# A change to a kernel

A Trainium2 kernel in raw Bass. Each change is traced through the code before it is run; then its result is given, and at the end why.

## The inputs

From the reference program:

~~~python
kernel_name = 'mk_sandwich_d1_jaxref_r4_687e42'
~~~

The reference program's inputs, by name, type and shape:

~~~text
L0_attn_x: float32 [8, 512, 256]
L0_attn_W_in: float32 [1088, 256]
L0_attn_dw_weight: float32 [512, 4]
L0_attn_dw_bias: float32 [512]
L0_attn_W_bc: float32 [4096, 512]
L0_attn_W_out: float32 [256, 512]
L0_attn_skip: float32 [512]
L0_attn_A_log: float32 [32, 32]
L0_attn_dt_bias: float32 [32]
L0_ffn_W1: float32 [1024, 256]
L0_ffn_b1: float32 [1024]
L0_ffn_W2: float32 [256, 1024]
L0_ffn_b2: float32 [256]
~~~

## The kernel

This version passes the check below. Parts that the changes do not touch are left out, as marked.

~~~python
from contextlib import ExitStack
import concourse.bass as bass
from concourse import mybir
F32 = mybir.dt.float32
ALU = mybir.AluOpType
ACT = mybir.ActivationFunctionType
AX = mybir.AxisListType
P = 128
B, T, D = 8, 512, 256
TT = T // P
KD = D // P
DI = 512
KI = DI // P
# ... lines 14 to 18 left out
FF = 1024
KF = FF // P
# ... lines 21 to 29 left out
    def __init__(self, ctx, nc, name, per, step=1, credited=True):
        self.sem, self.per, self.step = ctx.enter_context(nc.semaphore(name)), per, step
        self.given = per if credited else 0
    def at(self, b, item):
        return (b * self.per + self.given + item + 1) * self.step
class Own:
    def __init__(self, sem):
        self.sem, self.n = sem, 0
    def one(self):
        self.n += 1
        return 1
# ... lines 41 to 44 left out
def project(nc, a, dram):
    with ExitStack() as ctx:
        def sb(name, shape):
            return ctx.enter_context(nc.sbuf_tensor(name, shape, F32))
        def sem(name):
            return ctx.enter_context(nc.semaphore(name))
# ... lines 51 to 66 left out
        gate = sb("gate", [P, KI, T])
        svg = sb("svg", [P, KI, T])
# ... lines 69 to 82 left out
        def sig(name, per, step=1, credited=True):
# ... lines 84 to 87 left out
        const_set = sem("p_const_set")
# ... lines 89 to 114 left out
        with nc.Block() as block:
            @block.sync
            def _(sp):
# ... lines 118 to 123 left out
                with sp.Fori(0, B) as b:
# ... lines 125 to 129 left out
                    sp.dma_start(dram["gateT"][b], gate.ap()).then_inc(gate_stored.sem, gate_stored.step)
# ... lines 131 to 141 left out
                    sp.dma_start(dram["svgT"][b], svg.ap()).then_inc(svg_stored.sem, svg_stored.step)
# ... lines 143 to 196 left out
            def _(act):
# ... lines 198 to 200 left out
                act.wait_ge(const_set, 4)
# ... lines 202 to 209 left out
                def body(b, last):
# ... lines 211 to 227 left out
                    for i in range(KI):
                        act.wait_ge(tile_made.sem, tile_made.at(b, KI + i))
                        act.activation(gate[:, i, :], ps_w[(KI + i) % BANKS].ap(), ACT.Silu).then_inc(gate_ready.sem, gate_ready.step)
# ... lines 231 to 245 left out
            def _(dve):
                for s in (var_ready, xn_ready, one_ez_ready, steps_ready, conv_ready, svg_ready):
                    dve.sem_inc(s.sem, s.given * s.step)
                dve.memset(vraw.ap(), 0.0).then_inc(const_set, 1)
                dve.memset(zero.ap(), 0.0).then_inc(const_set, 1)
                dve.memset(E.ap(), 1.0).then_inc(const_set, 1)
                dve.memset(eps.ap(), LN_EPS).then_inc(const_set, 1)
                dve.wait_ge(consts_in, 96)
                dve.wait_ge(const_set, 4)
                own = Own(own_dve)
                def layernorm(b):
# ... lines 257 to 268 left out
                    for t in range(TT):
                        dve.tensor_scalar(xn[:, t, :], x[:, t, :], mv[:, t, 0:1], rstd[:, t:t + 1],
                                          ALU.subtract, ALU.mult).then_inc(xn_ready.sem, xn_ready.step)
                def convolve(b, taps_):
                    for k in taps_:
                        for i in range(KI):
# ... lines 275 to 277 left out
                            if k == 0:
                                dve.tensor_scalar(conv[:, i, :], src, taps[:, i, 0:1], dw_bias[:, i:i + 1],
                                                  ALU.mult, ALU.add).then_inc(own.sem, own.one())
                            else:
                                ins = dve.scalar_tensor_tensor(out=conv[:, i, :], in0=src, scalar=taps[:, i, k:k + 1],
                                                               in1=conv[:, i, :], op0=ALU.mult, op1=ALU.add)
# ... lines 284 to 286 left out
                def one_plus_exp(b):
# ... lines 288 to 290 left out
                    dve.tensor_scalar(w.ap(), ez.ap(), 1.0, None, ALU.add).then_inc(one_ez_ready.sem, one_ez_ready.step)
                def step_sizes(b):
# ... lines 293 to 298 left out
                    dve.tensor_tensor(dt.ap(), dt.ap(), ez.ap(), ALU.mult).then_inc(own.sem, own.one())
                    dve.wait_ge(exps_ready.sem, exps_ready.at(b, 2))
                    dve.tensor_scalar(kd.ap(), ek.ap(), 1.0, 1.0 / K_MAX, ALU.add, ALU.mult).then_inc(own.sem, own.one())
                    dve.wait_ge(own.sem, own.n)
                    dve.tensor_tensor(dt.ap(), dt.ap(), lz.ap(), ALU.mult).then_inc(own.sem, own.one())
# ... lines 304 to 307 left out
                    dve.tensor_tensor(kd.ap(), kd.ap(), dt.ap(), ALU.mult).then_inc(own.sem, own.one())
                    dve.wait_ge(own.sem, own.n)
                    dve.tensor_scalar(kd.ap(), kd.ap(), 1.0, None, ALU.add).then_inc(own.sem, own.one())
                    dve.wait_ge(own.sem, own.n)
                    for c in range(2):
                        dve.tensor_tensor_scan(E[:, c, 1:], halves(kd)[:, c, :], halves(zero)[:, c, :], 1.0,
                                               ALU.mult, ALU.add).then_inc(own.sem, own.one())
                    dve.wait_ge(own.sem, own.n)
                    dve.reciprocal(halves(e_inv), E[:, :, 1:]).then_inc(own.sem, own.one())
                    dve.tensor_tensor(halves(beta), halves(dt), E[:, :, 0:C], ALU.mult).then_inc(own.sem, own.one())
                    dve.wait_ge(own.sem, own.n)
                    dve.scalar_tensor_tensor(out=n_alpha.ap(), in0=dt.ap(), scalar=-1.0, in1=e_inv.ap(),
                                             op0=ALU.mult, op1=ALU.mult).then_inc(own.sem, own.one())
                    dve.tensor_copy(e_last.ap(), halves(e_inv)[:, :, C - 1]).then_inc(own.sem, own.one())
                    dve.wait_ge(own.sem, own.n)
                    dve.tensor_tensor(gd.ap(), n_alpha.ap(), beta.ap(), ALU.mult).then_inc(steps_ready.sem, steps_ready.step)
                def body(b, last):
# ... lines 325 to 333 left out
                    for i in range(KI):
                        dve.wait_ge(val_ready.sem, val_ready.at(b, i))
                        dve.scalar_tensor_tensor(out=svg[:, i, :], in0=val[:, i, :], scalar=skip[:, i:i + 1],
                                                 in1=gate[:, i, :], op0=ALU.mult, op1=ALU.mult).then_inc(svg_ready.sem, svg_ready.step)
# ... lines 338 to 345 left out
def mix(nc, a, dram):
# ... lines 347 to 350 left out
    with ExitStack() as ctx:
        def sb(name, shape):
            return ctx.enter_context(nc.sbuf_tensor("m_" + name, shape, F32))
        def ps(name):
            return ctx.enter_context(nc.psum_tensor("m_ps_" + name, [P, T], F32))
        def sem(name):
            return ctx.enter_context(nc.semaphore("m_" + name))
        def sig(name, per, step=1, credited=True):
# ... lines 359 to 365 left out
        one = sb("one", [P, 1])
# ... lines 367 to 403 left out
        const_set = sem("const_set")
# ... lines 405 to 421 left out
        sums_made = sig("sums_made", HG)
# ... lines 423 to 456 left out
        with nc.Block() as block:
            @block.sync
            def _(sp):
# ... lines 460 to 512 left out
                sp.wait_ge(const_set, 6)
# ... lines 514 to 551 left out
            def _(pe):
                for s in (a_made, *val_used, sums_made, scales_made, g_made, kT_made, dX_made, y_made, even_outputs):
                    pe.sem_inc(s.sem, s.given * s.step)
                pe.wait_ge(consts_in, 80)
                pe.wait_ge(const_set, 6)
# ... lines 557 to 569 left out
                def sum_squares(b, group):
# ... lines 571 to 575 left out
                    mm.then_inc(sums_made.sem, sums_made.step)
# ... lines 577 to 688 left out
            def _(act):
# ... lines 690 to 693 left out
                act.wait_ge(const_set, 6)
# ... lines 695 to 716 left out
                def evacuate(b, group, j, loads=True):
# ... lines 718 to 721 left out
                    act.wait_ge(sums_made.sem, sums_made.at(b, group - 1))
# ... lines 723 to 727 left out
                def norms(b, group):
                    act.wait_ge(sums_made.sem, sums_made.at(b, group))
# ... lines 730 to 816 left out
            def _(dve):
# ... lines 818 to 820 left out
                dve.memset(one.ap(), 1.0).then_inc(const_set, 1)
                dve.memset(scale_rows.ap(), 0.0).then_inc(const_set, 1)
                dve.memset(e_end.ap(), 1.0).then_inc(const_set, 1)
                dve.memset(factor.ap(), 1.0).then_inc(const_set, 1)
                dve.memset(ps_y.ap(), 0.0).then_inc(const_set, 1)
                dve.memset(carry.ap(), 1.0).then_inc(const_set, 1)
                own = Own(own_dve)
                dve.wait_ge(const_set, 6)
# ... lines 829 to 840 left out
                def step_psi(b, half, first, last):
                    for i in range(first, last):
# ... lines 843 to 845 left out
                        if i % 2 == 0:
                            dve.tensor_tensor(prod.ap().rearrange("p r k c -> p r (k c)"),
                                              psi[:, half, t].rearrange("p r k c -> p r (k c)"),
                                              shear[:, half, t].rearrange("p k c -> p (k c)").unsqueeze(1
                                              ).to_broadcast([P, 2, 2 * HALF * NC]), ALU.mult).then_inc(steps.sem, steps.one())
                        else:
                            ins = dve.tensor_tensor(psi[:, half, t + 1], psi[:, half, t],
                                                    prod[:, :, ::-1, :], ALU.add)
                            ins.then_inc(steps.sem, steps.one()) if t < C - 1 else ins.then_inc(stepped.sem, stepped.step)
                def step_rows(b, half, t):
                    before = steps.n
                    for row in range(2):
                        if t:
                            dve.wait_ge(steps.sem, before if row else before - 1)
                        dve.tensor_tensor(prod[:, row], psi[:, half, t, row], shear[:, half, t],
                                          ALU.mult).then_inc(steps.sem, steps.one())
                    for row in range(2):
                        dve.wait_ge(steps.sem, before + 1 + row)
                        ins = dve.tensor_tensor(psi[:, half, t + 1, row], psi[:, half, t, row],
                                                prod[:, row, ::-1, :], ALU.add)
                        ins.then_inc(steps.sem, steps.one()) if row == 0 or t < C - 1 else ins.then_inc(stepped.sem, stepped.step)
                def log_sum(b, group):
                    dve.wait_ge(log_ready.sem, log_ready.at(b, group))
                    dve.tensor_tensor_scan(det[group % 2].ap(), carry.ap().rearrange("p c t -> p (c t)"),
                                           det[group % 2].ap(), 0.0, ALU.mult, ALU.add).then_inc(sum_ready.sem, sum_ready.step)
# ... lines 871 to 877 left out
                def scales(b, group, between):
                    dve.wait_ge(compact_in.sem, compact_in.at(b, (group + 1) * NJ - 1))
                    dve.tensor_scalar(compact.ap(), compact.ap(), NORM_EPS, None, ALU.add).then_inc(own.sem, own.one())
# ... lines 881 to 886 left out
                    dve.tensor_tensor(compact.ap(), compact.ap(), factor.ap(), ALU.mult).then_inc(rows_ready.sem, rows_ready.step)
# ... lines 888 to 895 left out
                def body(b, last):
                    for group in range(HG):
# ... lines 898 to 912 left out
                        dve.tensor_tensor(r4[:, 0:2, :], r4[:, 0:2, :], ps_g[:, 0:2, :], ALU.mult).then_inc(own.sem, own.one())
# ... lines 914 to 916 left out
                        dve.tensor_tensor(r4[:, 2:4, :], r4[:, 2:4, :], ps_g[:, 2:4, :], ALU.mult).then_inc(scaled.sem, scaled.step)
# ... lines 918 to 923 left out
                        dve.tensor_tensor(by_chunk(k.ap()), over_rows_of(r4[:, 0, :]),
                                          psi_g[:, :, 0, :, 0:C], ALU.mult).then_inc(own.sem, own.one())
                        kz_made = own.n
                        advance(1)
                        dve.tensor_tensor(by_chunk(kt.ap()), over_rows_of(r4[:, 1, :]),
                                          psi_g[:, :, 1, :, 1:], ALU.mult).then_inc(own.sem, own.one())
# ... lines 930 to 933 left out
                        dve.tensor_tensor(r4[:, 2:4, :], r4[:, 2:4, :],
                                          det[s].ap().unsqueeze(1).to_broadcast([P, 2, T]), ALU.mult).then_inc(own.sem, own.one())
                        c_scaled = own.n
                        dve.wait_ge(own.sem, kx_made)
                        dve.tensor_tensor(k.ap(), k.ap(), kt.ap(), ALU.add).then_inc(k_ready.sem, k_ready.step)
# ... lines 939 to 941 left out
                        dve.tensor_tensor(by_chunk(kt.ap()), over_rows_of(r4[:, 2, :]),
                                          psi_g[:, :, 1, :, 1:], ALU.mult).then_inc(own.sem, own.one())
                        advance(1)
                        dve.tensor_tensor(by_chunk(q[s].ap())[:, ::-1], over_rows_of(r4[:, 3, :]),
                                          psi_g[:, :, 0, :, 1:], ALU.mult).then_inc(raw_used.sem, raw_used.step)
# ... lines 947 to 955 left out
                        dve.tensor_tensor(end.ap(), det_end.unsqueeze(1).to_broadcast([P, 2, NC]), e_end[:, :, group, :],
                                          ALU.mult).then_inc(own.sem, own.one())
# ... lines 958 to 960 left out
                        dve.tensor_tensor(coef.ap(), psi_g[:, ::-1, ::-1, :, C].rearrange("p r k c -> p k r c"),
                                          end.ap().unsqueeze(2).to_broadcast([P, 2, 2, NC]),
                                          ALU.mult).then_inc(coef_ready.sem, coef_ready.step)
# ... lines 964 to 970 left out
                        for c in range(NC - 1):
                            if c:
                                dve.tensor_tensor(V.ap(), dX[:, c], X[:, c - 1], ALU.add).then_inc(own.sem, own.one())
# ... lines 974 to 977 left out
                            dve.tensor_tensor(cross.ap(), coef[:, :, :, c].unsqueeze(3).to_broadcast([P, 2, 2, DH]),
                                              into.unsqueeze(1).to_broadcast([P, 2, 2, DH]), ALU.mult).then_inc(own.sem, own.one())
# ... lines 980 to 985 left out
                            if c == NC // 2:
                                for two in range(2):
                                    heads = slice(two * 2, two * 2 + 2)
                                    dve.wait_ge(g_made.sem, g_made.at(b, group))
                                    dve.tensor_tensor(g[:, heads, :].rearrange("p h (c t) -> p h c t", c=PAIRS),
                                                      ps_g[:, heads, 0:PAIRS * C].rearrange("p h (c t) -> p h c t", c=PAIRS),
                                                      causal.ap().unsqueeze(1).unsqueeze(1).to_broadcast([P, 2, PAIRS, C]),
                                                      ALU.mult).then_inc(g_ready.sem, g_ready.step)
# ... lines 994 to 1000 left out
def ffn(nc, a, dram, out):
    F32R = mybir.dt.float32r
    with ExitStack() as ctx:
        def sb(name, shape, dt=F32):
            return ctx.enter_context(nc.sbuf_tensor("f_" + name, shape, dt))
        def sem(name):
            return ctx.enter_context(nc.semaphore("f_" + name))
        def sig(name, per, step=1, credited=True):
            return Signal(ctx, nc, "f_" + name, per, step, credited)
        ident = sb("ident", [P, P])
        ones = sb("ones", [P, P])
        w_out = sb("w_out", [P, KI, D])
        w1 = sb("w1", [P, KD, FF])
        w2 = sb("w2", [P, KF, D])
# ... lines 1015 to 1017 left out
        t2 = sb("t2", [P, KF, D], F32R)
        b1 = sb("b1", [P, KF])
        b2 = sb("b2", [P, D])
        eps = sb("eps", [P, 1])
        total = sb("total", [P, 2])
        half = sb("half", [P, 2])
        nhalf = sb("nhalf", [P, 2])
        y = [sb(f"y{s}", [P, KI, T]) for s in range(2)]
        gate = [sb(f"gate{s}", [P, KI, T]) for s in range(2)]
        svg = [sb(f"svg{s}", [P, KI, T]) for s in range(2)]
        x = [sb(f"x{s}", [P, TT, D]) for s in range(2)]
        x1 = [sb(f"x1{s}", [P, TT, D]) for s in range(2)]
        proj = sb("proj", [P, TT, D])
        stats = sb("stats", [P, TT, 6])
        mv = [sb(f"mv{n}", [P, TT, 2]) for n in range(3)]
        sd = [sb(f"sd{n}", [P, TT]) for n in range(3)]
        rstd = [sb(f"rstd{n}", [P, TT]) for n in range(3)]
        on = sb("on", [P, TT, D])
        xn = sb("xn", [P, TT, D])
        xh = sb("xh", [P, KD, T], F32R)
        xl = sb("xl", [P, KD, T], F32R)
        g = sb("g", [P, KF, T])
        gh = sb("gh", [P, KF, T], F32R)
        gl = sb("gl", [P, KF, T], F32R)
        o2 = sb("o2", [P, TT, D])
        res = sb("res", [P, TT, D])
        ps_o = [ctx.enter_context(nc.psum_tensor(f"f_ps_o{k}", [P, 2, D], F32)) for k in range(2)]
        ps_x = [ctx.enter_context(nc.psum_tensor(f"f_ps_x{k}", [P, T], F32)) for k in range(KD)]
        ps_h = [ctx.enter_context(nc.psum_tensor(f"f_ps_h{k}", [P, T], F32)) for k in range(2)]
        ps_2 = [ctx.enter_context(nc.psum_tensor(f"f_ps_2{k}", [P, 2, D], F32)) for k in range(2)]
        consts_in = sem("consts_in")
        weights_in = sem("weights_in")
        const_set = sem("const_set")
        sums_made = sem("sums_made")
        ternary_ready = sem("ternary_ready")
        x_in = [sig(f"x_in{s}", 1, 16) for s in range(2)]
        y_in = [sig(f"y_in{s}", 3, 16) for s in range(2)]
        gated = sig("gated", 1)
        proj_made = sig("proj_made", 1)
        proj_ready = sig("proj_ready", 2)
        proj_used = sig("proj_used", 1)
        x1_ready = sig("x1_ready", 1)
        var_ready = sig("var_ready", 2)
        sd_ready = sig("sd_ready", 2)
        var2_ready = sig("var2_ready", 1)
        sd2_ready = sig("sd2_ready", 1)
        xn_ready = sig("xn_ready", 1)
        xT_made = sig("xT_made", 1)
        xh_ready = sig("xh_ready", KD)
        xl_ready = sig("xl_ready", KD)
        h_made = sig("h_made", KF)
        g_ready = sig("g_ready", KF)
        gh_ready = sig("gh_ready", KF)
        gl_ready = sig("gl_ready", KF)
        o2_made = sig("o2_made", 1)
        o2_ready = sig("o2_ready", 1)
        res_ready = sig("res_ready", 1)
        res_stored = sig("res_stored", 1, 16)
        own_dve, own_pool = sem("own_dve"), sem("own_pool")
        def rows(eng, body):
            for s in range(2):
                body(s, s, 0, 3)
            with eng.Fori(1, B // 2 - 1) as i:
                for s in range(2):
                    body(i * 2 + s, s, i, 3)
            for s in range(2):
                body(B - 2 + s, s, B // 2 - 1, 1 - s)
        with nc.Block() as block:
            @block.sync
            def _(sp):
                for dst, src in ((ident, a["ident"]), (b1, a["b1"])):
                    sp.dma_start(dst.ap(), src).then_inc(consts_in, 16)
                sp.dma_start(b2.ap(), a["b2"].to_broadcast([P, D])).then_inc(consts_in, 16)
                for s in (*x_in, *y_in):
                    sp.sem_inc(s.sem, s.given * s.step)
                def load_gates(b, s):
                    for dst, name in ((gate, "gateT"), (svg, "svgT")):
                        sp.dma_start(dst[s].ap(), dram[name][b]).then_inc(y_in[s].sem, y_in[s].step)
                def load_y(b, s):
                    src = dram["yT"][b].rearrange("g c t -> (g c) t").rearrange("(k p) t -> p k t", p=P)
# ... lines 1098 to 1109 stand in the diff
                    for s in range(2):
                        sp.wait_ge(gated.sem, gated.at(i * 2 + s, 0))
                        load_gates(i * 2 + s + 2, s)
                        sp.wait_ge(proj_made.sem, proj_made.at(i * 2 + s, 0))
                        load_y(i * 2 + s + 2, s)
                        sp.wait_ge(x1_ready.sem, x1_ready.at(i * 2 + s, 0))
                        load_x(i * 2 + s + 2, s)
            @block.gpsimd
            def _(pool):
# ... lines 1119 to 1125 stand in the diff
                    pool.wait_ge(own.sem, own.n)
                    pool.sem_clear(own.sem)
                    own.n = 0
                rows(pool, body)
            @block.tensor
            def _(pe):
                for s in (proj_made, xT_made, h_made, o2_made):
                    pe.sem_inc(s.sem, s.given * s.step)
                pe.wait_ge(consts_in, 64)
                def project_out(b, s, t):
                    if t == 0:
                        pe.wait_ge(gated.sem, gated.at(b, 0))
                        pe.wait_ge(proj_ready.sem, proj_ready.at(b, -1))
                    for k in range(KI):
                        mm = pe.matmul(ps_o[t // 2][:, t % 2, :], y[s][:, k, t * P:(t + 1) * P], w_out[:, k, :],
                                       start=(k == 0), stop=(k == KI - 1), skip_group_check=True)
                    if t == TT - 1:
                        mm.then_inc(proj_made.sem, proj_made.step)
                def transpose_xn(b):
                    pe.wait_ge(xn_ready.sem, xn_ready.at(b, 0))
                    pe.wait_ge(xl_ready.sem, xl_ready.at(b, -1))
                    for k in range(KD):
# ... lines 1148 to 1158 stand in the diff
                pe.wait_ge(ternary_ready, 2)
                def body(b, s, i, left):
                    pe.wait_ge(xl_ready.sem, xl_ready.at(b, KD - 1))
                    for f in range(KF):
                        pe.wait_ge(g_ready.sem, g_ready.at(b, f - 2))
                        for k in range(KD):
                            for part in (xh, xl):
                                mm = pe.matmul(ps_h[f % 2].ap(), t1[:, k, f * P:(f + 1) * P], part[:, k, :],
                                               start=(k == 0 and part is xh), stop=(k == KD - 1 and part is xl))
                        mm.then_inc(h_made.sem, h_made.step)
                    if left > 1:
                        for t in range(TT):
                            project_out(b + 2, s, t)
                    if left:
                        transpose_xn(b + 1)
                    pe.wait_ge(gl_ready.sem, gl_ready.at(b, KF - 1))
                    pe.wait_ge(o2_ready.sem, o2_ready.at(b, -1))
                    for t in range(TT):
                        for f in range(KF):
                            for part in (gh, gl):
                                mm = pe.matmul(ps_2[t // 2][:, t % 2, :], part[:, f, t * P:(t + 1) * P], t2[:, f, :],
                                               start=(f == 0 and part is gh), stop=(f == KF - 1 and part is gl),
                                               skip_group_check=True)
                    mm.then_inc(o2_made.sem, o2_made.step)
                rows(pe, body)
            @block.scalar
            def _(act):
                for s in (sd_ready, sd2_ready, proj_ready, xh_ready, g_ready, gh_ready, res_stored):
                    act.sem_inc(s.sem, s.given * s.step)
                act.wait_ge(consts_in, 64)
                act.wait_ge(const_set, 4)
                def deviation(b, n):
                    act.wait_ge(var_ready.sem, var_ready.at(b, n))
                    act.activation(sd[n].ap(), mv[n][:, :, 1], ACT.Sqrt, bias=eps.ap()).then_inc(sd_ready.sem, sd_ready.step)
                def copy_projection(b):
                    act.wait_ge(proj_made.sem, proj_made.at(b, 0))
                    act.wait_ge(proj_used.sem, proj_used.at(b, -1))
                    for n in range(2):
                        act.activation(proj[:, 2 * n:2 * n + 2, :], ps_o[n].ap(), ACT.Copy).then_inc(proj_ready.sem, proj_ready.step)
                def high_part(b):
                    act.wait_ge(xT_made.sem, xT_made.at(b, 0))
                    act.wait_ge(h_made.sem, h_made.at(b, -1))
                    for k in range(KD):
                        act.activation(xh[:, k, :], ps_x[k].ap(), ACT.Copy).then_inc(xh_ready.sem, xh_ready.step)
                def store(b):
                    act.wait_ge(res_ready.sem, res_ready.at(b, 0))
                    act.dma_start(out[b].rearrange("(t p) d -> p t d", p=P), res.ap()).then_inc(res_stored.sem, res_stored.step)
                copy_projection(0)
                deviation(0, 0)
                deviation(0, 1)
                copy_projection(1)
                high_part(0)
                deviation(1, 0)
                def body(b, s, i, left):
                    act.wait_ge(o2_made.sem, o2_made.at(b, -1))
                    for f in range(KF):
                        act.wait_ge(h_made.sem, h_made.at(b, f))
                        act.wait_ge(gl_ready.sem, gl_ready.at(b - 1, f))
                        act.activation(g[:, f, :], ps_h[f % 2].ap(), ACT.Gelu, bias=b1[:, f:f + 1]).then_inc(g_ready.sem, g_ready.step)
                        act.wait_ge(g_ready.sem, g_ready.at(b, f))
                        act.activation(gh[:, f, :], g[:, f, :], ACT.Copy).then_inc(gh_ready.sem, gh_ready.step)
                    if not (isinstance(b, int) and b == 0):
                        store(b - 1)
                    if left:
                        deviation(b + 1, 1)
                    if left > 1:
                        copy_projection(b + 2)
                    if left:
                        high_part(b + 1)
                    if left > 1:
                        deviation(b + 2, 0)
                    act.wait_ge(var2_ready.sem, var2_ready.at(b, 0))
                    act.activation(sd[2].ap(), mv[2][:, :, 1], ACT.Sqrt, bias=eps.ap()).then_inc(sd2_ready.sem, sd2_ready.step)
                rows(act, body)
                store(B - 1)
                act.wait_ge(res_stored.sem, res_stored.at(B - 1, 0))
            @block.vector
            def _(dve):
                for s in (var_ready, var2_ready, proj_used, x1_ready, xn_ready, xl_ready, gl_ready, o2_ready, res_ready):
                    dve.sem_inc(s.sem, s.given * s.step)
                own = Own(own_dve)
                dve.memset(ones.ap(), 1.0).then_inc(const_set, 1)
                dve.memset(eps.ap(), LN_EPS).then_inc(const_set, 1)
                def moments(src, n, signal):
                    for t in range(TT):
                        dve.bn_stats(stats[:, t, :], src(t)).then_inc(own.sem, own.one())
                    dve.wait_ge(own.sem, own.n)
                    for t in range(TT):
                        ins = dve.bn_aggr(mv[n][:, t, :], stats[:, t, :])
                        ins.then_inc(own.sem, own.one()) if t < TT - 1 else ins.then_inc(signal.sem, signal.step)
                def normalise(dst, src, n, count=None):
                    for t in range(TT):
                        ins = dve.tensor_scalar(dst[:, t, :], src(t), mv[n][:, t, 0:1], rstd[n][:, t:t + 1],
                                                ALU.subtract, ALU.mult)
                        ins.then_inc(own.sem, own.one()) if count is None or t < TT - 1 else ins.then_inc(count.sem, count.step)
                def projection_moments(b):
                    dve.wait_ge(proj_ready.sem, proj_ready.at(b, 1))
                    moments(lambda t: proj[:, t, :], 0, var_ready)
                def first_residual(b, s, i):
                    dve.wait_ge(sd_ready.sem, sd_ready.at(b, 0))
                    dve.reciprocal(rstd[0].ap(), sd[0].ap()).then_inc(own.sem, own.one())
                    dve.wait_ge(own.sem, own.n)
                    normalise(on, lambda t: proj[:, t, :], 0, proj_used)
                    dve.wait_ge(own.sem, own.n)
                    dve.wait_ge(proj_used.sem, proj_used.at(b, 0))
                    dve.wait_ge(x_in[s].sem, x_in[s].at(i, 0))
                    dve.tensor_tensor(x1[s].ap(), x[s].ap(), on.ap(), ALU.add).then_inc(x1_ready.sem, x1_ready.step)
                    dve.wait_ge(x1_ready.sem, x1_ready.at(b, 0))
                    moments(lambda t: x1[s][:, t, :], 1, var_ready)
                def second_norm(b, s):
                    dve.wait_ge(sd_ready.sem, sd_ready.at(b, 1))
                    dve.reciprocal(rstd[1].ap(), sd[1].ap()).then_inc(own.sem, own.one())
                    dve.wait_ge(own.sem, own.n)
                    dve.wait_ge(xT_made.sem, xT_made.at(b, -1))
                    normalise(xn, lambda t: x1[s][:, t, :], 1, xn_ready)
                def low_part(b):
                    dve.wait_ge(h_made.sem, h_made.at(b, -1))
                    for k in range(KD):
                        dve.wait_ge(xh_ready.sem, xh_ready.at(b, k))
                        dve.tensor_tensor(xl[:, k, :], ps_x[k].ap(), xh[:, k, :].bitcast(F32), ALU.subtract).then_inc(xl_ready.sem, xl_ready.step)
                dve.wait_ge(weights_in, 32)
                flat = [w.ap().rearrange("p k o -> p (k o)") for w in (w1, w2)]
                for n in range(2):
                    dve.tensor_reduce(total[:, n:n + 1], flat[n], AX.X, ALU.add,
                                      apply_absolute_value=True).then_inc(const_set, 1)
                dve.wait_ge(sums_made, 1)
                dve.tensor_scalar(half.ap(), ps_h[0][:, 0:2], 1.0 / (D * FF), NORM_EPS, ALU.mult, ALU.max).then_inc(own.sem, own.one())
                dve.wait_ge(own.sem, own.n)
                dve.tensor_scalar(nhalf.ap(), half.ap(), -0.5, None, ALU.mult).then_inc(own.sem, own.one())
                dve.wait_ge(own.sem, own.n)
                dve.tensor_scalar(half.ap(), half.ap(), 0.5, None, ALU.mult).then_inc(own.sem, own.one())
                dve.wait_ge(own.sem, own.n)
                for n, (w, tern) in enumerate(((flat[0], t1), (flat[1], t2))):
                    dve.tensor_scalar(above.ap(), w, half[:, n:n + 1], None, ALU.is_gt).then_inc(own.sem, own.one())
                    dve.tensor_scalar(below.ap(), w, nhalf[:, n:n + 1], None, ALU.is_lt).then_inc(own.sem, own.one())
                    dve.wait_ge(own.sem, own.n)
# ... lines 1295 to 1300 stand in the diff
                projection_moments(1)
                low_part(0)
                dve.wait_ge(own.sem, own.n)
                dve.sem_clear(own.sem)
                own.n = 0
                def body(b, s, i, left):
                    dve.wait_ge(o2_made.sem, o2_made.at(b, -1))
                    for f in range(KF):
                        dve.wait_ge(gh_ready.sem, gh_ready.at(b, f))
                        dve.tensor_tensor(gl[:, f, :], g[:, f, :], gh[:, f, :].bitcast(F32), ALU.subtract).then_inc(gl_ready.sem, gl_ready.step)
                        if left and f == KF // 2 - 1:
                            first_residual(b + 1, 1 - s, i + s)
                    if left:
                        second_norm(b + 1, 1 - s)
                    if left > 1:
                        projection_moments(b + 2)
                    if left:
                        low_part(b + 1)
                    dve.wait_ge(o2_made.sem, o2_made.at(b, 0))
                    for half_ in range(2):
                        ins = dve.tensor_tensor(o2[:, 2 * half_:2 * half_ + 2, :], ps_2[half_].ap(),
                                                b2.ap().unsqueeze(1).to_broadcast([P, 2, D]), ALU.add)
                        ins.then_inc(o2_ready.sem, o2_ready.step) if half_ else ins.then_inc(own.sem, own.one())
                    dve.wait_ge(own.sem, own.n)
                    dve.wait_ge(o2_ready.sem, o2_ready.at(b, 0))
                    moments(lambda t: o2[:, t, :], 2, var2_ready)
                    dve.wait_ge(sd2_ready.sem, sd2_ready.at(b, 0))
                    dve.reciprocal(rstd[2].ap(), sd[2].ap()).then_inc(own.sem, own.one())
                    dve.wait_ge(own.sem, own.n)
                    normalise(o2, lambda t: o2[:, t, :], 2)
                    dve.wait_ge(own.sem, own.n)
                    dve.wait_ge(res_stored.sem, res_stored.at(b, -1))
                    dve.tensor_tensor(res.ap(), x1[s].ap(), o2.ap(), ALU.add).then_inc(res_ready.sem, res_ready.step)
                    dve.wait_ge(own.sem, own.n)
                    dve.sem_clear(own.sem)
                    own.n = 0
                rows(dve, body)
def build(nc, a, out):
    def scratch(name, *shape):
        return nc.dram_tensor("scratch_" + name, shape, F32, kind="Internal").ap()
    dram = {
        "shear": scratch("shear", B, 2, H, T), "beta": scratch("beta", B, H, T), "dt": scratch("dt", B, H, T),
        "e_inv": scratch("e_inv", B, H, T), "gd": scratch("gd", B, H, T), "e_end": scratch("e_end", B, H, NC),
        "valT": scratch("valT", B, P, KI, T), "gateT": scratch("gateT", B, P, KI, T),
        "svgT": scratch("svgT", B, P, KI, T), "u": scratch("u", B, P, HG, TT, HP * DH),
        "norm": scratch("norm", 2, NJ * HP, T), "yT": scratch("yT", B, HG, HP * DH, T),
    }
    project(nc, a, dram)
    mix(nc, a, dram)
    ffn(nc, a, dram, out)
_OUTS = [((B, T, D), "float32")]
def kernel(L0_attn_x, L0_attn_W_in, L0_attn_dw_weight, L0_attn_dw_bias, L0_attn_W_bc, L0_attn_W_out, L0_attn_skip,
           L0_attn_A_log, L0_attn_dt_bias, L0_ffn_W1, L0_ffn_b1, L0_ffn_W2, L0_ffn_b2):
    import numpy as np
    import concourse.bacc as _bacc
    from concourse.bass_utils import run_bass_kernel_spmd as _run
    def tiles(v):
        v = np.asarray(v)
        return v.reshape(-1, P, *v.shape[1:]).swapaxes(0, 1)
    w_in = np.asarray(L0_attn_W_in)
    steps = w_in[2 * DI:].reshape(H, 2, D)
    w_bc = np.asarray(L0_attn_W_bc).reshape(HG, HP, NJ, N, KI, P)
    p = np.arange(P)
    arrays = {
        "x": L0_attn_x,
        "w_inT": np.concatenate([w_in[:2 * DI], steps[:, 0], steps[:, 1]]).T,
        "taps": tiles(L0_attn_dw_weight), "dw_bias": tiles(L0_attn_dw_bias), "skip": tiles(L0_attn_skip),
        "dt_bias": np.repeat(np.asarray(L0_attn_dt_bias), TT).reshape(P, 1),
        "w_bcT": w_bc.transpose(0, 2, 5, 4, 1, 3).reshape(HG, NJ, P, KI * P),
        "a_log": np.asarray(L0_attn_A_log).reshape(HG, P).T,
        "w_outT": np.asarray(L0_attn_W_out).T,
        "w1T": np.asarray(L0_ffn_W1).T, "b1": tiles(L0_ffn_b1),
        "w2T": np.asarray(L0_ffn_W2).T, "b2": np.asarray(L0_ffn_b2).reshape(1, D),
        "ident": np.eye(P, dtype=np.float32),
        "head_sum": (p[:, None] // N == np.arange(N)[None]).astype(np.float32),
        "causal": (p[:, None] <= p[None]).astype(np.float32),
        "head_block": np.repeat((p[:, None] // N == np.arange(HP)[None]).astype(np.float32), DH, axis=1),
    }
    arrays = {k: np.ascontiguousarray(v) for k, v in arrays.items()}
    nc = _bacc.Bacc("TRN2", target_bir_lowering=False, num_devices=1)
# ... lines 1381 to 1386 left out
~~~

## The check

Each version is built for the chip and then run in the instruction-level simulator with its race detector on. The run must end, and the outputs must be finite and agree with the reference within bounds. A version can fail by a data race, a semaphore race, a deadlock, NaN or inf, wrong values, a read of memory that it has not written, or a refusal by the build. The simulator fills memory that was never written with NaN and refuses most reads of bytes that still belong to an earlier tile. The race detector takes semaphore waits and drains, with what follows from them, as order. Queue order serves between TensorE's matmuls and transposes, except in the row-tile case below; on another engine it does not order a compute instruction's write after an earlier compute instruction's read, whatever the distance. It also counts as data races, when nothing orders them, two engines on one PSUM bank and 32-partition quadrant, reads included; two matmuls from different row tiles of one tiling mode into one bank and quadrant; and two Pool instructions in which different Q7 cores both read or both write the same 16 partitions, the cores being counted from each operand's start partition. A wait on an engine's compute instruction covers its earlier compute instructions. Most reads of SBUF or PSUM bytes last written under another tensor's name are refused, padding included.

## Change 1, to the kernel above

~~~diff
--- before.py
+++ after.py
@@ -1098,12 +1098,12 @@
                     sp.dma_start(y[s].ap(), src).then_inc(y_in[s].sem, y_in[s].step)
                 def load_x(b, s):
                     sp.dma_start(x[s].ap(), a["x"][b].rearrange("(t p) d -> p t d", p=P)).then_inc(x_in[s].sem, x_in[s].step)
+                sp.dma_start(w1.ap(), a["w1T"].rearrange("(k p) o -> p k o", p=P)).then_inc(weights_in, 16)
+                sp.dma_start(w2.ap(), a["w2T"].rearrange("(k p) o -> p k o", p=P)).then_inc(weights_in, 16)
                 for s in range(2):
                     load_y(s, s)
                     load_gates(s, s)
                     if s == 0:
-                        sp.dma_start(w1.ap(), a["w1T"].rearrange("(k p) o -> p k o", p=P)).then_inc(weights_in, 16)
-                        sp.dma_start(w2.ap(), a["w2T"].rearrange("(k p) o -> p k o", p=P)).then_inc(weights_in, 16)
                         sp.dma_start(w_out.ap(), a["w_outT"].rearrange("(k p) o -> p k o", p=P)).then_inc(consts_in, 16)
                     load_x(s, s)
                 with sp.Fori(0, B // 2 - 1) as i:
@@ -1119,7 +1119,11 @@
                 pool.sem_inc(gated.sem, gated.given * gated.step)
                 own = Own(own_pool)
                 def body(b, s, i, left):
+                    if isinstance(b, int) and b == 0:
+                        return
                     pool.wait_ge(y_in[s].sem, y_in[s].at(i, 2))
+                    if isinstance(b, int) and b == 1:
+                        pool.wait_ge(gated.sem, gated.at(0, 0))
                     pool.tensor_tensor(y[s].ap(), y[s].ap(), gate[s].ap(), ALU.mult).then_inc(own.sem, own.one())
                     pool.wait_ge(own.sem, own.n)
                     pool.tensor_tensor(y[s].ap(), y[s].ap(), svg[s].ap(), ALU.add).then_inc(gated.sem, gated.step)
@@ -1148,11 +1152,10 @@
                         for t in range(TT):
                             mm = pe.transpose(ps_x[k][:, t * P:(t + 1) * P], xn[:, t, k * P:(k + 1) * P], ident.ap())
                     mm.then_inc(xT_made.sem, xT_made.step)
+                pe.wait_ge(const_set, 4)
+                pe.matmul(ps_h[0][:, 0:2], ones.ap(), total.ap(), start=True, stop=True).then_inc(sums_made, 1)
                 for t in range(TT):
                     project_out(0, 0, t)
-                    if t == 0:
-                        pe.wait_ge(const_set, 4)
-                        pe.matmul(ps_h[0][:, 0:2], ones.ap(), total.ap(), start=True, stop=True).then_inc(sums_made, 1)
                 for t in range(TT):
                     project_out(1, 1, t)
                 transpose_xn(0)
@@ -1295,6 +1298,10 @@
                     dve.tensor_tensor(tern.ap().rearrange("p k o -> p (k o)"), above.ap(), below.ap(),
                                       ALU.subtract).then_inc(ternary_ready, 1)
                     dve.wait_ge(ternary_ready, n + 1)
+                dve.wait_ge(y_in[0].sem, y_in[0].at(0, 2))
+                dve.tensor_tensor(y[0].ap(), y[0].ap(), gate[0].ap(), ALU.mult).then_inc(own.sem, own.one())
+                dve.wait_ge(own.sem, own.n)
+                dve.tensor_tensor(y[0].ap(), y[0].ap(), svg[0].ap(), ALU.add).then_inc(gated.sem, gated.step)
                 projection_moments(0)
                 first_residual(0, 0, 0)
                 second_norm(0, 0)
~~~

### Trace

1. The hunks in order.
 - Hunk 1 moves the `w1` and `w2` loads (semaphore `weights_in`) ahead of `load_y(0, 0)`; the `w_out` load stays.
 - Hunk 2 makes the Pool body return for b = 0 and gives b = 1 a wait on `gated`.
 - Hunk 3 hoists the sums matmul (`ones`, `total`, `ps_h[0]`, `sums_made`) and its `const_set` wait ahead of `project_out(0, 0, 0)`.
 - Hunk 4 has Vector compute the row-0 gating on `y[0]`, `gate[0]`, `svg[0]`, with semaphores `y_in[0]`, `own_dve`, `gated`.

2. SP order. Does any count change? `weights_in` still gets two increments of 16, and Vector waits for 32. `consts_in` still gets ident, b1, b2 and `w_out`, 64 in all, which is what PE and ACT wait for. Both totals need every DMA, so completion order among them is immaterial. None of the prologue DMAs printed has a wait in front of it. `w1` and `w2` are separate tensors that nothing else in this block writes, and their first readers are the reductions after `dve.wait_ge(weights_in, 32)`.

3. Values of `y_in[0]`. It has per 3, step 16, given 3. SP adds the credit of 48, and `load_y(0, 0)` plus two gate loads add 48, which makes 96. Vector waits for `at(0, 2)` = (0 + 3 + 2 + 1) * 16 = 96, so all three transfers must have landed in full. Could a load for row 2 fill part of that count? Those loads follow `sp.wait_ge(gated.sem, gated.at(0, 0))`, and row 0's increment on `gated` comes from Vector after its own wait for 96. The count cannot be met by other increments.

4. Values of `gated`. Per 1, step 1, given 1, so `at(0, 0)` = 2, `at(1, 0)` = 3, `at(2, 0)` = 4, `at(7, 0)` = 9. Pool adds the credit of 1 by `pool.sem_inc`, Vector adds 1 for row 0, and Pool adds one for each of rows 1 to 7: the end value is 9, as before.

5. Two engines now increment `gated`. Could Pool's row-1 increment stand in for Vector's and let PE read an ungated `y[0]`? Without an order, credit plus row 1 would make 2. The added line `pool.wait_ge(gated.sem, gated.at(0, 0))` sits ahead of both row-1 instructions, so Pool's first body increment needs the value 2 already. Before that wait passes, only the credit and Vector's increment exist, and both are needed to reach 2. The order of those two against each other does not matter, since no wait asks for 1 on the printed lines: PE's first is `gated.at(0, 0)` and SP's first is the same. Value 3 means Vector's and Pool's row 1 both completed, value 4 adds row 2, and so on in Pool's order.

6. Pool bodies by hand. b = 0 is the Python int 0 from `rows`, and returns with `own.n` at 0 and no instruction emitted. b = 1, s = 1, i = 0: wait `y_in[1]` for 96, wait `gated` for 2, multiply with own 1, wait 1, add with `gated`, then wait and `sem_clear`, with `own.n` set back to 0. The loop's first trip, i = 1, s = 0: b is an expression, so both `isinstance` tests fail; the wait is (1 * 3 + 3 + 2 + 1) * 16 = 144. `y_in[0]` reaches 96 plus three loads of row 2, 144. The last trips use ints 6 and 7, which equal neither 0 nor 1, so the normal path runs. Since the skipped body issued neither increment nor clear on `own_pool`, that semaphore's counts stay right.

7. Hazards on `gate[0]` and `svg[0]`. SP reloads them with row 2 after `gated` reaches 2. Vector's second instruction, the reader of `svg[0]`, carries that increment, and the reader of `gate[0]` was covered by `dve.wait_ge(own.sem, own.n)` before the second was issued. Both reads precede the reload.

8. Hazards on `y[0]`. Vector writes the product and then reads it. The Trainium skill's page on VectorE says the drain does not make a same-engine read-after-write safe, so the wait between them is required, and it is there. The sum is written with the `gated` increment, and PE's t = 0 call waits `gated.at(0, 0)` = 2 before reading. SP's `load_y(2, 0)` waits `proj_made.at(0, 0)` after the `gated` wait, so it follows PE's reads and Vector's write. Pool touches `y[0]` first in row 2, after 144. All is ordered through semaphores.

9. The `own_dve` count. At the new code `own.n` holds the increments of half, nhalf, half and four comparisons; the multiply adds one and the wait asks for the exact total. The add signals `gated` instead and contributes nothing to own, so later waits and the clear before `body` stay consistent. The earlier clear-free prologue leaves nothing stale.

10. Operands: all three tensors are fp32 SBUF of shape [128, 4, 512] starting at partition 0. Vector allows two SBUF inputs in the same quadrant, and the in-place output has the same pattern. The names `y`, `gate`, `svg` and `gated` come from the enclosing function, and the printed Vector code rebinds none of them. The definitions of `above`, `below` and `t1` fall in left-out lines 1015 to 1017, ahead of `y`, so they are not views of it.

11. The hoisted matmul. PE waits `consts_in` 64, then `const_set` 4: the two memsets and the two reductions. Vector issues all four without any wait on PE, so there is no cycle. Vector then waits `sums_made` 1 and reads `ps_h[0]`; PE meanwhile writes only `ps_o` and `ps_x` until `pe.wait_ge(ternary_ready, 2)`. Each of those tensors is one 2 KiB bank, and there are 2 + 2 + 2 + 2 = 8 of them, so no bank is shared with the read.

12. Deadlock search. Vector at the new wait depends on SP's unconditional loads. Pool's row 1 depends on Vector. PE's `project_out(0)` depends on Vector's gating, which depends on `sums_made`, now issued before that call. Had the matmul remained after the t = 0 wait on `gated`, there would be a cycle: PE waiting for gating, Vector for sums. Hunk 3 removes it. ACT's `copy_projection(0)` follows PE, and Vector's `projection_moments(0)` follows ACT. PE's `project_out(1)` waits for `gated` 3 and for ACT's copy, neither of which needs a later PE instruction. The chain ends.

13. Arithmetic is unchanged: row 0 is multiplied and added in fp32 on Vector instead of Pool, with the same two steps. Weighing it all, the riskiest new access is PE's read of `y[0]` under a semaphore with two incrementing engines. Pool's added wait for `gated.at(0, 0)` closes it, and the hoisted matmul closes the only possible cycle. The forecast is a pass, with a small residue for how the semaphore check treats Pool's credit and Vector's increment, which are mutually unordered.

Verdict before the run: it passes the check (chance of passing: 90 in 100).

### Result

The version passed the check.

## Why change 1 passed

A near version deadlocked:

~~~text
DeadlockException: Deadlock detected!
simulate(): machine quiescent with 16 timeline(s) still parked — deadlock:
  core 0 I-10424: parked on SemWait { wait: SyncWait { sync_type: semaphore, id: 195, ant_name: Some("f_gated"), wait_mode: sem_ge_imm, wait_value: Some(2), wait_reg: None }, receive_overhead_ns: 35 }
  core 0 I-10474: parked on SemWait { wait: SyncWait { sync_type: semaphore, id: 195, ant_name: Some("f_gated"), wait_mode: sem_ge_imm, wait_value: Some(2), wait_reg: None }, receive_overhead_ns: 12 }
[cut]
~~~

From that version to this one:

~~~diff
--- before.py
+++ after.py
@@ -1153,9 +1153,8 @@
                             mm = pe.transpose(ps_x[k][:, t * P:(t + 1) * P], xn[:, t, k * P:(k + 1) * P], ident.ap())
                     mm.then_inc(xT_made.sem, xT_made.step)
+                pe.wait_ge(const_set, 4)
+                pe.matmul(ps_h[0][:, 0:2], ones.ap(), total.ap(), start=True, stop=True).then_inc(sums_made, 1)
                 for t in range(TT):
                     project_out(0, 0, t)
-                    if t == 0:
-                        pe.wait_ge(const_set, 4)
-                        pe.matmul(ps_h[0][:, 0:2], ones.ap(), total.ap(), start=True, stop=True).then_inc(sums_made, 1)
                 for t in range(TT):
                     project_out(1, 1, t)
~~~

The change makes Vector the gater of row 0: its last added instruction is now the increment that takes `gated` from its credit of 1 to 2, which `project_out(0, 0, 0)` waits for. Vector reaches that instruction only after `dve.wait_ge(sums_made, 1)`, and PE's sums matmul makes that increment. PE must therefore issue the matmul before it waits for `gated`. The hoisted `pe.wait_ge(const_set, 4)` and the matmul after it ensure this. Their inputs are two memsets and two reductions, which need no PE result.

In the near version the matmul stands behind the t = 0 call. PE waits for `gated` 2, Vector waits for `sums_made` 1, and neither moves. The message shows two waits parked on `f_gated` at value 2. Likely one is PE's `gated.at(0, 0)`; the other is Pool's added wait. Vector's park lies in the cut part. The differing lines are only the position of the matmul and its wait, so the rule comes from the code, and the message agrees.

The second risk is two incrementing engines on `gated`. `pool.wait_ge(gated.sem, gated.at(0, 0))` keeps row 1's increment behind Vector's, so the value 2 always includes row 0. A version without that wait is not run.

The trace in hindsight. The forecast was right. Step 12 decided it: it names the cycle that a matmul left after the t = 0 wait would form, and the near version's run bears that out. Recounted: `gated` 2, 3, 4 and 9, `y_in[0]` 96 and 144, and eight PSUM banks all hold. Step 10 rested on left-out lines for `above`, `below` and `t1`, a guess at their definitions. The doubt left in step 13, Pool's credit and Vector's increment being mutually unordered, is settled for the checker: it accepted them. The pass shows nothing about a chip.

To carry over. When work that feeds an in-order engine's wait moves to another engine, list what that other engine waits for first, and check that the waiting engine issues every such producer ahead of the wait. If the moved work also increments a shared semaphore, check that the old incrementer cannot supply the same value early.
